# A change to a kernel

A Trainium2 kernel in raw Bass. Each change is traced through the code before it is run; then its result is given, and at the end why.

## The inputs

From the reference program:

~~~python
kernel_name = 'mk_xattn_ffn_d2_seqx_r4_8f49d8'
~~~

The reference program's inputs, by name, type and shape:

~~~text
x: float32 [8, 256, 256]
ctx_768: float32 [8, 256, 192]
mask_BxS_bf1: bool [8, 256]
mask_BxS2_bf1: bool [8, 256]
L0_xattn_Wq: float32 [256, 128]
L0_xattn_Wk: float32 [192, 128]
L0_xattn_Wv: float32 [192, 256]
L0_xattn_W_film_in: float32 [256, 512]
L0_xattn_b_film_in: float32 [512]
L0_xattn_W_film_out: float32 [256, 512]
L0_xattn_b_film_out: float32 [512]
L0_xattn_g_norm_in: float32 [256]
L0_xattn_b_norm_in: float32 [256]
L0_xattn_g_norm_out: float32 [256]
L0_xattn_b_norm_out: float32 [256]
L0_xattn_g_ffn: float32 [256]
L0_xattn_b_ffn: float32 [256]
L0_xattn_W1: float32 [256, 1024]
L0_xattn_b1: float32 [1024]
L0_xattn_W2: float32 [1024, 256]
L0_xattn_b2: float32 [256]
L0_xattn_log_dt: float32 [256]
L0_xattn_A_re: float32 [256, 64]
L0_xattn_A_im: float32 [256, 64]
L0_xattn_C_re: float32 [256, 64]
L0_xattn_C_im: float32 [256, 64]
L0_xattn_D_skip: float32 [256]
L0_xattn_mod_gate: float32 []
L0_ffn_q_nw: float32 [255, 256]
L0_ffn_q_nb: float32 [255]
L0_ffn_q_w1: float32 [256, 256, 16]
L0_ffn_q_b1: float32 [256, 16]
L0_ffn_q_w2: float32 [256, 16, 256]
L0_ffn_q_b2: float32 [256, 256]
L0_ffn_k_nw: float32 [255, 256]
L0_ffn_k_nb: float32 [255]
L0_ffn_k_w1: float32 [256, 256, 16]
L0_ffn_k_b1: float32 [256, 16]
L0_ffn_k_w2: float32 [256, 16, 256]
L0_ffn_k_b2: float32 [256, 256]
L0_ffn_v_nw: float32 [255, 256]
L0_ffn_v_nb: float32 [255]
L0_ffn_v_w1: float32 [256, 256, 16]
L0_ffn_v_b1: float32 [256, 16]
L0_ffn_v_w2: float32 [256, 16, 256]
L0_ffn_v_b2: float32 [256, 256]
L0_ffn_f_nw: float32 [255, 256]
L0_ffn_f_nb: float32 [255]
L0_ffn_f_w1: float32 [256, 256, 16]
L0_ffn_f_b1: float32 [256, 16]
L0_ffn_f_w2: float32 [256, 16, 256]
L0_ffn_f_b2: float32 [256, 256]
L1_xattn_wq: float32 [256, 256]
L1_xattn_bq: float32 [256]
L1_xattn_wk: float32 [192, 256]
L1_xattn_bk: float32 [256]
L1_xattn_wv: float32 [192, 256]
L1_xattn_bv: float32 [256]
L1_xattn_wo: float32 [256, 256]
L1_xattn_bo: float32 [256]
L1_ffn_router_w: float32 [256, 8]
L1_ffn_router_bias: float32 []
L1_ffn_gate_w: float32 [8, 256, 128]
L1_ffn_up_w: float32 [8, 256, 128]
L1_ffn_down_w: float32 [8, 128, 256]
L1_ffn_s_gate_w: float32 [256, 512]
L1_ffn_s_up_w: float32 [256, 512]
L1_ffn_s_down_w: float32 [512, 256]
~~~

## The kernel

This version passes the check below. Parts that the changes do not touch are left out, as marked.

~~~python
from contextlib import ExitStack
import numpy as np
import concourse.bass as bass
from concourse import mybir
ALU = mybir.AluOpType
ACT = mybir.ActivationFunctionType
AX_X = mybir.AxisListType.X
F32 = mybir.dt.float32
BF16 = mybir.dt.bfloat16
I32 = mybir.dt.int32
U8 = mybir.dt.uint8
P = 128
B = 8
S = 256
D = 256
DCTX = 192
CP = DCTX // 2
ST = S // P
DC = D // P
NT = B * ST
# ... lines 21 to 28 left out
NN, NL, LW, DEPTH = 255, 256, 16, 8
# ... lines 30 to 56 left out
def wait_apart(eng, handle, value):
    eng.to_reg(value)
    eng.wait_ge(handle, 1)
    eng.wait_ge(handle, value)
# ... lines 61 to 74 left out
    def mark(self, ins):
        self.n += 1
        ins.then_inc(self.s, 1)
        return self.n
    def wait(self, n=None):
# ... lines 80 to 83 left out
    def wait_apart(self):
        wait_apart(self.eng, self.s, self.base + self.n)
    def end(self):
        assert self.n == self.per, f"the turn has {self.n} steps"
class Core:
    def __init__(self, nc, ctx, dram):
        self.nc, self.ctx, self.dram, self.own = nc, ctx, dram, []
# ... lines 91 to 96 left out
        self.loads = [self.sem("x_loaded"), self.sem("ctx_loaded")]
        self.setup = self.sem("constants_set")
# ... lines 99 to 102 left out
    def sb(self, ctx, name, shape, dt=F32, side="left"):
        return ctx.enter_context(self.nc.sbuf_tensor(name, shape, dt, side=side))
    def shared(self, ctx, name, *parts):
        sizes = [[int(np.prod(shape)) for shape in part] for part in parts]
        whole = self.sb(ctx, name, [P, max(sum(n) for n in sizes)])
        views = []
        for part, n in zip(parts, sizes):
            at = 0
            for shape, k in zip(part, n):
                v = whole[:, at:at + k]
                if len(shape) == 2:
                    v = v.rearrange("p (a b) -> p a b", a=shape[0])
                if len(shape) == 3:
                    v = v.rearrange("p (a b c) -> p a b c", a=shape[0], b=shape[1])
                views.append(v)
                at += k
        return views
    def ps(self, ctx, name, shape, dt=F32):
        return ctx.enter_context(self.nc.psum_tensor(name, shape, dt))
    def sem(self, name):
        handle = self.nc.alloc_semaphore(name=name)
        self.own.append(handle)
        return handle
    def lasting_sem(self, name):
        return self.nc.alloc_semaphore(name=name)
    def phase(self, stage, *args, **kwargs):
        self.own = []
        stage(self, *args, **kwargs)
        self.nc.clear_and_free_semaphores(self.own)
        self.nc.all_engine_barrier()
    def flag(self, name, per=1):
        return Signal(self.sem(name), per)
# ... lines 135 to 145 left out
        def sb(name, shape, dt=F32):
            return core.sb(ctx, "a_" + name, shape, dt)
# ... lines 148 to 194 left out
def first_stage(core, ctx, kr, ki, weights, leaves, tokens):
    nc, dram = core.nc, core.dram
    R = H0 * ST
    HALF = R // 2
    HD = D // 2
    with ExitStack() as own:
        def sb(name, shape, dt=F32):
            return core.sb(own, name, shape, dt)
        def shared(name, *parts):
            return core.shared(own, name, *parts)
# ... lines 205 to 212 left out
        dcr, dci, etop = shared("s4_dC_a_etop", [[HD], [HD]], [[R, TOPK]])
# ... lines 214 to 217 left out
        *tmp, film_t = shared("s4_steps_a_film", [[HD]] * 8, [[DC, D]])
        zr, pair = shared("s4_Z_re_a_pair", [[NCP, HD]], [[HALF, S]])
        zi, xn2, v2 = shared("s4_Z_im_a_third", [[NCP, HD]], [[ST, D], [ST, D]])
        part0, rest = shared("s4_product0_a_rest", [[NA // 2, HD]], [[R, S]])
        part1, prob = shared("s4_product1_a_prob", [[NA // 2, HD]], [[R, S]])
        part = [part0, part1]
        (wr, wi, gr, gi, act1, prod, f_out, spec, yspec, attnT, ctT, x1, xt0, xt1, h, hT, xr,
         out) = shared("s4_tables_a_work",
# ... lines 226 to 236 left out
        st, mv = sb("a_stats", [P, 2, ST, 6]), sb("a_mean_var", [P, 2, ST, 2])
# ... lines 238 to 240 left out
        xnT, qk, score = sb("a_xnT", [P, DC, S]), sb("a_qk", [P, 2, S]), sb("a_score", [P, R, S])
        top = sb("a_top", [P, R, TOPK])
        nmax, einv = sb("a_nmax", [P, R]), sb("a_einv", [P, R])
        pA, pB, pC, pH = (core.ps(own, "a_ps" + n, [P, 2, S]) for n in "ABCH")
        pW = core.ps(own, "a_psW", [P, 4, 2, S])
        pk = pW[0:NA].rearrange("a k h s -> a (k h s)").rearrange("a (d h c) -> a d h c", d=HD, h=2)
        log_in, fields, kdft_in, x_first = (core.sem("s4_" + n) for n in (
            "log_dt_in", "fields_in", "kernel_dft_in", "x_first_in"))
        chain, tables_built, picked = (core.sem("s4_" + n) for n in ("steps", "leaf_tables", "picks"))
        asked, given, g_blank, khalf = (core.sem("s4_" + n) for n in (
            "act_asked", "act_given", "G_blank", "K_half"))
        tables, kdone, kevac, fdone, spectrum_in = (core.sem("s4_" + n) for n in (
            "tables", "k", "k_evac", "f", "spectrum_in"))
        film_set = core.sem("a_film_set")
        sig = core.flag
        masks, bias_cast, bias_rest = (core.sem("a_" + n) for n in ("masks", "bias_cast",
# ... lines 257 to 271 left out
        hT_ps, hT_sb = sig("a_hT_ps"), sig("a_hT_sb")
        up_ps, up_sb = sig("a_up_ps", HC), sig("a_up", HC)
        dn_ps, dn_sb = sig("a_down_ps"), sig("a_down")
        o_var, o_rs, o_sb, done = sig("a_o_var"), sig("a_o_rstd"), sig("a_o"), sig("a_done")
# ... lines 276 to 282 stand in the diff
            return (ksb[NA * q:NA * (q + 1)].rearrange("a (h d) c -> a h d c", h=2)[:, :, d],
                    pk[:, d, :, 2 * q:2 * q + 2].rearrange("a d h c -> a h d c"))
        with nc.Block() as block:
            @block.sync
            def _(sp):
# ... lines 288 to 304 left out
            def _(pool):
                do = Chain(pool, core.sem("a_pool_steps"))
                wide = [P, ST, D]
                def factors(f):
                    q, n = slice(f * ST, (f + 1) * ST), ST
# ... lines 310 to 317 left out
                def next_factors(n):
                    reached_apart(pool, n_var, n)
                    q = slice(n * ST, (n + 1) * ST)
                    do(standard_factors(core, pool, do, tokens.factor[:, q], n_hold[:],
                                        tokens.mv[:, q, 1]))
# ... lines 323 to 334 left out
                def root(n, var, rs, i):
                    reached_apart(pool, var, i)
                    do(rstd_of(pool, do, rstd[:, n, :], mv[:, n, :, 1], half[:, 0:ST]))
                    do(pool.tensor_tensor(off[:, n, :], mv[:, n, :, 0], rstd[:, n, :], ALU.mult))
                    pool.tensor_scalar(off[:, n, :], off[:, n, :], -1.0, None, ALU.mult
                                       ).then_inc(rs.s, 1)
# ... lines 341 to 366 left out
                def step(i):
# ... lines 368 to 371 left out
                    if has(z):
# ... lines 373 to 376 left out
                        root(1, o_var, o_rs, z)
                        reached(pool, o_sb, z)
                        do(pool.tensor_tensor(out[:], out[:], g_out[:].unsqueeze(1)
                                              .to_broadcast(wide), ALU.mult))
# ... lines 381 to 387 stand in the diff
                        pool.tensor_tensor(f_out[:, :, D:2 * D], f_out[:, :, D:2 * D],
                                           xn[m % SLOTS][:], ALU.add).then_inc(xt_pre.s, 1)
                        reached(pool, spec_sb, m)
                        pool.wait_ge(spectrum_in, 2)
# ... lines 392 to 428 left out
                for i in STEPS[1:]:
                    step(i)
            @block.scalar
            def _(act):
                def bias_parts():
# ... lines 434 to 436 left out
                    for r in (slice(32, 64), slice(64, 65)):
# ... lines 438 to 467 left out
                def projected(f):
                    reached(act, xT_ps, f)
                    act.activation(xnT[:], pA[:], ACT.Copy).then_inc(xT_sb.s, 1)
# ... lines 471 to 581 left out
            def _(dve):
                do = Chain(dve, chain)
                def stats(buffer, mean_var, tiles, src, signal):
# ... lines 585 to 622 left out
                def pairs_of(b):
                    reached(dve, taken, b)
                    for n in range(2):
                        q = slice(n * HALF, (n + 1) * HALF)
# ... lines 627 to 632 left out
                def step(i):
                    m, b, e, z = i, i + 1, i - 1, i - 2
                    if has(e):
# ... lines 636 to 644 left out
                        stats(st[:, 0], mv[:, 0], range(ST), lambda t: x_e[:, t, :], h_var)
                    if has(z):
# ... lines 647 to 651 left out
                        stats(st[:, 1], mv[:, 1], range(ST), lambda t: xr[:, t, :], o_var)
# ... lines 653 to 655 left out
                    if has(m):
# ... lines 657 to 663 left out
                                pW[:, t, 0, :], ALU.mult, ALU.mult))
                        do.wait()
                        dve.tensor_tensor(x1[:], x1[:], pW[:, 0:2, 1, :], ALU.add
# ... lines 667 to 673 stand in the diff
                            eight(b, r)
                            take(r, range(R))
                        eight(b, 3)
# ... lines 677 to 685 left out
                def next_stats(n):
                    reached(dve, done, n)
                    released(dve, n_var, n)
                    for t in range(ST):
                        do.mark(dve.bn_stats(n_st[:, t, :], core.x[:, n * ST + t, :]))
                    do.wait_apart()
                    for t in range(ST):
                        last = dve.bn_aggr(tokens.mv[:, n * ST + t, :], n_st[:, t, :])
                    last.then_inc(n_var.s, 1)
                def x_stats(f):
                    stats(x_st, x_mv, range(f * ST, (f + 1) * ST), lambda t: core.x[:, t, :], x_var)
# ... lines 697 to 814 left out
            def _(pe):
# ... lines 816 to 825 left out
                def values(f, g):
                    at = f * S + g * P
# ... lines 828 to 876 left out
                def step(i):
# ... lines 878 to 950 left out
                    if has(f):
# ... lines 952 to 956 left out
                        for c in range(DC):
                            pe.matmul(pB[:, 0, :], wq[:, c, :], xnT[:, c, :], start=(c == 0),
# ... lines 959 to 968 left out
                    if has(f):
# ... lines 970 to 973 left out
                        for t in range(ST):
                            for n in range(H0):
                                r = slice(DH0 * n, DH0 * (n + 1))
                                q = slice(DH0 * n, DH0 * n + 1)
# ... lines 978 to 984 left out
                    if has(m):
# ... lines 986 to 990 left out
                        for t in range(ST):
                            for part in range(2):
                                for k in range(2):
                                    last = pe.matmul(pA[:, t, :],
                                                     idft[:, k, part, t * P:(t + 1) * P],
                                                     yspec[:, part, k * D:(k + 1) * D],
                                                     start=(part == 0 and k == 0),
                                                     stop=(part == 1 and k == 1))
# ... lines 999 to 1004 left out
                for i in STEPS:
                    step(i)
def standard_factors(core, pool, do, out, hold, var):
    do(rstd_of(pool, do, out, var, core.minus_half[:]))
    do(pool.tensor_tensor(hold, var, out, ALU.mult))
    do.mark(pool.tensor_tensor(hold, hold, out, ALU.mult))
    do.wait_apart()
    do(pool.tensor_scalar(hold, hold, D / (D - 1), None, ALU.mult))
    do.mark(pool.tensor_tensor(hold, hold, core.plus_half[:], ALU.pow))
# ... lines 1014 to 1019 stand in the diff
        self.factor = core.sb(ctx, "token_factor", [P, NT])
class Norms:
    def __init__(self, core, ctx, name, kinds, tiles=ST):
        self.core, self.kinds, self.tiles = core, kinds, tiles
        self.st = core.sb(ctx, name + "_stats", [P, tiles, 6])
        self.mv = core.sb(ctx, name + "_mean_var", [P, kinds, tiles, 2])
        self.rstd = core.sb(ctx, name + "_rstd", [P, kinds, tiles])
        self.half = core.sb(ctx, name + "_minus_half", [P, tiles])
        self.var = core.flag(name + "_var", kinds)
        self.rs = core.flag(name + "_rs", kinds)
    def stats(self, dve, do, n, src):
        for t in range(self.tiles):
            do.mark(dve.bn_stats(self.st[:, t, :], src(t)))
        do.wait_apart()
        for t in range(self.tiles):
            last = dve.bn_aggr(self.mv[:, n, t, :], self.st[:, t, :])
        last.then_inc(self.var.s, 1)
    def root(self, pool, do, i, n):
        reached_apart(pool, self.var, i, n + 1)
        rstd_of(pool, do, self.rstd[:, n, :], self.mv[:, n, :, 1], self.half[:]
                ).then_inc(self.rs.s, 1)
    def normal(self, dve, i, n, dst, src):
        reached(dve, self.var, i, n + 1)
        reached(dve, self.rs, i, n + 1)
        for t in range(self.tiles):
            last = dve.tensor_scalar(dst[:, t, :], src(t), self.mv[:, n, t, 0:1],
                                     self.rstd[:, n, t:t + 1], ALU.subtract, ALU.mult)
        return last
GROUP = 8
NG8 = NL // GROUP
PAIRS8 = NG8 // 2
UNITS = NT + NG8 - 1
# ... lines 1052 to 1063 left out
class Leaves:
    def __init__(self, core, ctx):
        self.path = core.sb(ctx, "leaf_path", [P, 2, NL], BF16)
        self.table = core.sb(ctx, "leaf_table", [P, 2, NG8 + 1], BF16)
        self.tri = core.sb(ctx, "earlier_rows", [P, P], BF16)
        self.unit_leaf = core.sb(ctx, "unit_leaf", [P, NG8])
        self.group_no = core.sb(ctx, "group_no", [P, NG8])
# ... lines 1071 to 1074 left out
        self.ints = core.sb(ctx, "leaf_ints", [P, 2 + 4 + NT + 2 * NG8], I32)
        self.power = core.sb(ctx, "word_powers", [P, WORDS], I32)
        self.bit = core.sb(ctx, "word_bits", [P, WORDS])
    def build(self, pool, do):
        do(pool.memset(self.path[:], 0.0))
        for level in range(DEPTH):
            nodes = 1 << level
            for c in range(1 if level < DEPTH - 1 else 2):
                for half, sign in enumerate((-1.0, 1.0)):
                    here = self.path[:, c, :].rearrange("p (a h i) -> p a h i", a=nodes, h=2)
                    here = here[:, :, half, :]
                    do(pool.affine_select(
                        out=here, in_=here, compare_op=ALU.not_equal, fill=sign,
# ... lines 1088 to 1090 left out
        for h in range(2):
            here = self.table[:, h, 0:NG8]
# ... lines 1093 to 1098 left out
        do(pool.affine_select(out=self.tri[:], in_=self.tri[:], compare_op=ALU.is_gt, fill=0.0,
                              base=0, pattern=[[1, P]], channel_multiplier=-1))
# ... lines 1101 to 1103 left out
        here = self.bit[:]
        do(pool.memset(here, 1.0))
        do(pool.affine_select(out=here, in_=here, compare_op=ALU.is_ge, fill=0.0, base=0,
                              pattern=[[-WORD, WORDS]], channel_multiplier=1))
        do(pool.affine_select(out=here, in_=here, compare_op=ALU.is_ge, fill=0.0, base=WORD - 1,
                              pattern=[[WORD, WORDS]], channel_multiplier=-1))
        n = 0
        for width, step, base, by_row in ((2, P, 0, 1), (4, NL, 0, 0), (NT, P, 0, 1),
                                          (NG8, 1, 0, 0), (NG8, P, 0, 1)):
# ... lines 1113 to 1116 left out
    def convert(self, dve, do):
        n = 2 + 4 + NT
        units = self.ints[:, n + NG8:n + 2 * NG8]
        do.mark(dve.tensor_copy(self.table[:, :, NG8], self.ints[:, 0:2]))
# ... lines 1121 to 1124 left out
        do.mark(dve.tensor_copy(self.group_no[:], self.ints[:, n:n + NG8]))
# ... lines 1126 to 1131 left out
class GroupWeights:
    def __init__(self, core, ctx):
        self.w1 = core.sb(ctx, "leaf_w1", [P, DC, NG8 * P])
        self.w2 = core.sb(ctx, "leaf_w2", [P, NG8 * D])
        self.b1 = core.sb(ctx, "leaf_b1", [P, 4, NG8])
# ... lines 1137 to 1141 left out
    def load_pair(self, sp, f, pair):
        at = (f * PAIRS8 + pair) * P
        rows = self.rows[at:at + P]
# ... lines 1145 to 1149 left out
    def load_biases(self, sp):
        for f in range(4):
            at = f * PAIRS8 * P
            rows = self.rows[at:at + PAIRS8 * P, DC * GH:DC * GH + 2]
            sp.dma_start(self.b1[:, f, :].rearrange("p (g c) -> p g c", c=2),
                         rows.rearrange("(g p) c -> p g c", p=P)).then_inc(self.b1_in, 16)
class Places:
    def __init__(self, core, ctx, nf):
        self.groups = core.sb(ctx, f"groups{nf}", [P, nf, NT, NG8], BF16)
        self.earlier = core.sb(ctx, f"earlier_groups{nf}", [P, nf, NT + 1, NG8], BF16)
class Routing:
    NF = 3
    ITEMS = B + 2 * B
    def __init__(self, core, ctx, tokens, leaves, places, rows, leaf_i, nw, xnT, banks):
        self.core, self.tokens, self.leaves = core, tokens, leaves
        self.places, self.rows, self.leaf_i, self.nw, self.xnT = places, rows, leaf_i, nw, xnT
# ... lines 1166 to 1172 stand in the diff
        self.psT = psX[0][:].rearrange("p (c s) -> p c s", c=DC)
        self.psG = psX[1][:, 0:ST * (NG8 + 1)].rearrange("p (t g) -> p t g", t=ST)
        self.psL, self.psS = ([b[:].rearrange("p (c s) -> p c s", c=2) for b in part]
                              for part in (psL, psS))
        self.loaded = [core.sem(f"r_loaded{f}") for f in range(self.NF)]
        (self.ready, self.var, self.rs, self.norm, self.T_ps, self.T_sb, self.L_ps, self.side_sb,
         self.S_ps, self.leaf_sb, self.G_ps, self.G_sb, self.routed, self.leaves_known) = (
            core.sem("r_" + n) for n in ("ready", "var", "factor_out", "norm", "T_ps", "T_sb", "L_ps",
# ... lines 1181 to 1185 left out
    def sync(self, sp):
        dram = self.core.dram
        for n, f in enumerate("qkv"):
            sp.dma_start(self.nw[:, n, :, :], dram[f"L0_ffn_{f}_nwT"]
                         .rearrange("(c p) n -> p c n", p=P)).then_inc(self.loaded[n], 16)
            nbs = dram[f"L0_ffn_{f}_nb"].rearrange("(n a) -> n a", a=1)
            sp.dma_start(self.nb[:, n, 0:1], nbs[0:P]).then_inc(self.loaded[n], 16)
# ... lines 1193 to 1202 stand in the diff
    def act_find(self, act, n):
        act.wait_ge(self.S_ps, n + 1)
        if n >= 2:
# ... lines 1206 to 1208 left out
    def act(self, act):
        for i in range(self.ITEMS + 1):
            if i < B:
                self.act_turned(act, i)
# ... lines 1213 to 1234 stand in the diff
                                     ALU.subtract, ALU.mult)
        last.then_inc(self.norm, 1)
    def dve_sides(self, dve, n):
        f = self.item(n)[1]
        nb = self.nb
        if n == 0 or n == B or n == B + 1:
            dve.wait_ge(self.loaded[f], 16 * 3)
            for c, k in enumerate((P, self.MASKED)):
# ... lines 1243 to 1248 left out
        for c, k in enumerate((P, self.MASKED)):
# ... lines 1250 to 1252 left out
    def dve_take(self, dve, do, n):
# ... lines 1254 to 1256 left out
        at = slice(b * ST, (b + 1) * ST)
        do.mark(dve.tensor_copy(groups[:, f, at, :], self.psG[:, :, 0:NG8]))
        dve.tensor_copy(self.rows[:, at, leaf_at(f)], self.psG[:, :, NG8]).then_inc(self.G_sb, 1)
# ... lines 1260 to 1284 left out
    def pe_logits(self, pe, n):
# ... lines 1286 to 1291 left out
        for c, k in enumerate((P, self.MASKED)):
            for d in range(DC):
                last = pe.matmul(self.psL[n % 2][0:k, c, :], self.nw[:, f, d, c * P:c * P + k],
                                 self.xnT[:, b, d, :], start=(d == 0), stop=(d == DC - 1))
        last.then_inc(self.L_ps, 1)
    def pe_follow(self, pe, n):
# ... lines 1298 to 1300 left out
        for h in range(2):
            for c, k in enumerate((P, self.MASKED)):
# ... lines 1303 to 1315 left out
class LeafBiases:
# ... lines 1317 to 1319 left out
        self.core, self.leaf_i = core, leaf_i
# ... lines 1321 to 1323 left out
    def gather(self, pool, b):
        n = b % self.SLOTS
        for f in range(3):
            for t in range(ST):
                pool.indirect_dma_start(
                    self.slots[n][:, f, t, :], None, self.core.dram["group_b2"],
                    bass.IndirectOffsetOnAxis(self.leaf_i[:, b * ST + t, f:f + 1], 0)
# ... lines 1331 to 1336 left out
class LastBiases:
    def __init__(self, core, leaf_i, weights):
        self.core, self.leaf_i, self.weights = core, leaf_i, weights
        self.added = core.lasting_sem("last_biases_added")
    def pool_ahead(self, pool):
        for t in range(NT):
            pool.indirect_dma_start(
                self.core.x[:, t, :], None, self.core.dram["group_b2"],
                bass.IndirectOffsetOnAxis(self.leaf_i[:, t, 3:4], 0),
                compute_op=ALU.add).then_inc(self.added, 16)
    def sync_ahead(self, sp):
        self.weights.load(sp)
# ... lines 1349 to 1355 stand in the diff
            return core.sb(own, f"{name}_{n}", shape, dt)
        run = [sb(f"start{n}", [P, NG8 // 2 + NG8]) for n in range(2)]
# ... lines 1358 to 1368 stand in the diff
        psX, psH = ([core.ps(own, f"{name}_ps{w}{n}", [P, 512]) for n in range(2)] for w in "XH")
        psY = [core.ps(own, f"{name}_psY{n}", [P, 512]) for n in range(3)]
        psZ = core.ps(own, f"{name}_psZ", [P, 512])
        counted, count_in, ranked, steps_at, words_ps, words_in = (
            core.sem(f"{name}_{n}") for n in ("counted", "count_in", "ranked", "steps_at", "words_ps",
                                              "words_in"))
        slots_in, chain = core.sem(name + "_slots_in"), core.sem(name + "_steps")
        placed = [core.sem(f"{name}_placed{f}") for f in range(nf)]
        tile_in = [core.sem(f"{name}_tile_in{n}") for n in range(RING)]
        stored = [core.sem(f"{name}_stored{t}") for t in range(NT)]
        x_ps, x_sb, w_sb, h_ps, h_act, h_sb, y_ps, y_sb, blank, token_in = (
            core.sem(f"{name}_{n}") for n in ("x_ps", "x_sb", "w_sb", "h_ps", "h_act", "h_sb",
                                              "y_ps", "y_sb", "blank", "token_in"))
        route = None
        if tokens:
            route = Routing(core, own, tokens, leaves, places, rows, leaf_i, nw, xnT,
                            (psX, psH, psY[1:3]))
        pair_base = weights.loads
        weights.loads += nf
# ... lines 1388 to 1391 left out
        def last_unit(t):
            return min(t + NG8 - 1, UNITS - 1)
# ... lines 1394 to 1398 left out
        def read_later(eng, found, f, u):
            if f == 0 and u == LATER:
                for k in range(1, nf):
                    found.append(read_words(eng, k))
        def next_group(eng, found, f, u, group):
            if u == 0:
                return 0
            at = u - 1
            bit = eng.alloc_register(f"{name}_bit{f}_{u}")
            here = eng.alloc_register(f"{name}_group{f}_{u}")
            eng.reg_alu(bit, found[f][at // WORD], at % WORD, ALU.logical_shift_right)
            eng.reg_alu(bit, bit, 1, ALU.bitwise_and)
            eng.reg_add(here, group, bit)
            return eng.snap(here, min_val=max(0, u - NT + 1), max_val=min(u, NG8 - 1))
        with nc.Block() as block:
            @block.gpsimd
            def _(pool):
                def place(f):
                    pool.wait_ge(slots_in, f + 1)
                    if route:
                        pool.wait_ge(route.norm, B)
                        pool.wait_ge(route.G_sb, route.ITEMS if f else B)
                    for t in range(NT):
                        pool.indirect_dma_start(
                            core.sorted_x[first + f],
                            bass.IndirectOffsetOnAxis(slot_i[:, f, t:t + 1], 0),
                            rows[:, t, 0:width(first + f)], None).then_inc(placed[f], 16)
                def give_back(f):
                    for t in range(NT):
                        pool.wait_ge(token_in, f * NT + t + 1)
                        pool.wait_ge(y_sb, no(f, last_unit(t)) + 1)
# ... lines 1430 to 1443 stand in the diff
                    give_back(f)
                for t in range(NT):
                    pool.wait_ge(stored[t], 16 * nf)
            @block.sync
            def _(sp):
                def tile(f, t):
                    n = f * NT + t
                    if t == 0:
                        sp.wait_ge(placed[f], 16 * NT)
                    if n >= RING:
                        sp.wait_ge(x_ps, n - RING + 1)
                        sp.wait_ge(token_in, n - RING + 1)
                    sp.dma_start(xs[n % RING][:, 0:width(first + f)],
                                 core.sorted_x[first + f][t * P:(t + 1) * P, :]
                                 ).then_inc(tile_in[n % RING], 16)
# ... lines 1459 to 1466 left out
                for t in range(RING):
                    tile(0, t)
                for f in range(nf):
                    for t in range(RING, NT):
                        tile(f, t)
                    if f + 1 < nf:
                        for j in range(EARLY):
                            pair(f + 1, j)
                        for t in range(RING):
                            tile(f + 1, t)
                        for j in range(EARLY, PAIRS8):
# ... lines 1478 to 1480 left out
            def _(act):
# ... lines 1482 to 1490 left out
                def fetch(f, u, g):
                    if u < NG8 and u % 2 == 0:
# ... lines 1493 to 1497 left out
                    act.activation(w1[n % 3][:], weights.w1[:, :, bass.ds(g * P, P)], ACT.Copy
                                   ).then_inc(w_sb, 1)
                def activate(f, u, g):
# ... lines 1501 to 1504 left out
                    act.activation(act_h[n % 2][:], psH[n % 2][:, 0:P],
                                   ACT.Gelu if gelu else ACT.Relu,
                                   bias=weights.b1[:, first + f, bass.ds(g, 1)]
# ... lines 1508 to 1519 left out
                for n, (f, u) in enumerate(order):
# ... lines 1521 to 1527 left out
                    elif u + 3 >= UNITS and f + 1 < nf:
                        turned(f + 1, u + 3 - UNITS)
            @block.vector
            def _(dve):
                do = Chain(dve, chain)
                LOW = NG8 // 2
                here = at[:].rearrange("p t g -> p (t g)")
                def starts(f, k):
                    if k == 0:
                        dve.wait_ge(counted, f + 1)
                        dve.tensor_copy(run[0][:, LOW + 1:], psZ[:, 0:NG8 - 1]
                                        ).then_inc(count_in, 1)
                        dve.wait_ge(count_in, f + 1)
                    for n in ((0, 1), (2, 3, 4))[k]:
                        old, new = run[n % 2], run[1 - n % 2]
                        by = 1 << n
                        do(dve.tensor_tensor(new[:, LOW:], old[:, LOW:],
                                             old[:, LOW - by:LOW - by + NG8], ALU.add))
# ... lines 1546 to 1561 left out
                def slots(f, k):
                    if k == 0:
                        dve.wait_ge(ranked, f + 1)
                        ranks = psZ if f else psY[0]
                        do(dve.tensor_tensor(at[:], ranks[:].rearrange("p (t g) -> p t g", g=NG8),
                                             run[1][:, LOW:].unsqueeze(1)
                                             .to_broadcast([P, NT, NG8]), ALU.add))
                        do(dve.tensor_tensor(here, here, places.groups[:, f]
                                             .rearrange("p t g -> p (t g)"), ALU.mult))
                    else:
                        do(dve.tensor_reduce(slot[:, f, :], at[:], AX_X, ALU.add))
                        dve.tensor_copy(slot_i[:, f, :], slot[:, f, :]).then_inc(slots_in, 1)
# ... lines 1574 to 1577 left out
                def rank_later(f, u):
                    if f or nf == 1:
# ... lines 1580 to 1591 left out
                        if u == at_u + 6:
                            slots(k, 1)
                        if u == at_u + 12:
                            pack(k)
# ... lines 1596 to 1603 stand in the diff
                    n = no(f, u)
                    dve.wait_ge(h_act, n + 1)
                    if n >= 2:
                        dve.wait_ge(y_ps, n - 1)
                    dve.scalar_tensor_tensor(hT[n % 2][:], xT[:, DC, bass.ds(g * -P + u * P, P)],
# ... lines 1609 to 1624 stand in the diff
                if route:
                    route.dve_first(dve, do)
                    for i in range(route.ITEMS + 2):
                        if i + 2 < B:
# ... lines 1629 to 1663 left out
                order = [(f, u) for f in range(nf) for u in range(UNITS)]
                for n, (f, u) in enumerate(order):
# ... lines 1666 to 1673 left out
                    elif u + 3 >= UNITS and f + 1 < nf:
# ... lines 1675 to 1679 left out
            def _(pe):
                def turn(f, t):
                    n = f * NT + t
                    pe.wait_ge(tile_in[n % RING], 16 * (n // RING + 1))
                    if n >= 2:
                        pe.wait_ge(x_sb, n - 1)
                    for c in range(DC):
                        pe.transpose(psX[n % 2][:, c * P:(c + 1) * P],
                                     xs[n % RING][:, c * P:(c + 1) * P], core.ident[:])
                    pe.transpose(psX[n % 2][:, DC * P:(DC + 1) * P],
                                 xs[n % RING][:, leaf_at(first + f):leaf_at(first + f) + 1]
# ... lines 1691 to 1798 left out
def token_attention(core, leaves, weights, places, rows, leaf_i, biases):
    nc, dram = core.nc, core.dram
    MASKED, SLOTS4 = 127, 4
    with ExitStack() as own:
        def sb(n, shape, dt=F32):
            return core.sb(own, "t_" + n, shape, dt)
# ... lines 1805 to 1819 left out
        loaded, ready = core.sem("t_loaded"), core.sem("t_ready")
        qkv_in = [core.sem(f"t_qkv_in{n}") for n in range(SLOTS4)]
        whole = core.sem("t_qkv_whole")
        qk_ps, qk_sb = ([core.sem(f"t_{w}{n}") for n in "qk"] for w in ("ps_", "sb_"))
        (s_ps, max_sb, p_sb, pT_ps, pT_sb, o_ps, y_sb, kept, yT_ps, yT_sb, l_ps, side_sb,
         f_ps, leaf_sb, g_ps, g_sb) = (
            core.sem("t_" + n) for n in ("s_ps", "max_sb", "p_sb", "pT_ps", "pT_sb",
                                         "o_ps", "y_sb", "y_kept", "yT_ps", "yT_sb", "l_ps",
                                         "side_sb", "f_ps", "leaf_sb", "g_ps", "g_sb"))
        mchain, ychain, cchain = (core.sem("t_dve_" + n) for n in ("max", "y", "count"))
        QKV = 3 * 16
        with nc.Block() as block:
            @block.sync
            def _(sp):
# ... lines 1834 to 1853 left out
            def _(pool):
# ... lines 1855 to 1859 left out
            def _(act):
# ... lines 1861 to 1895 left out
            def _(dve):
# ... lines 1897 to 1905 left out
                def result(b):
# ... lines 1907 to 1909 left out
                    for t in range(ST):
                        here = rows[:, b * ST + t, 0:D]
# ... lines 1912 to 1940 left out
                def take(b):
                    do = Chain(dve, cchain, b, 3)
                    dve.wait_ge(g_ps, b + 1)
                    at = slice(b * ST, (b + 1) * ST)
                    do.mark(dve.tensor_copy(places.groups[:, 0, at, :], psG[:, :, 0:NG8]))
                    dve.tensor_copy(rows[:, at, leaf_at(3)], psG[:, :, NG8]).then_inc(g_sb, 1)
# ... lines 1947 to 1979 left out
            def _(pe):
# ... lines 1981 to 2079 left out
        def sb(n, shape):
            return core.sb(ctx, "c_" + n, shape, side="right")
# ... lines 2082 to 2102 left out
def second_attention(core, weights, last, ahead):
    nc, dram = core.nc, core.dram
    PAIRS = H1 // 2
    with ExitStack() as own:
        def sb(n, shape, dt=F32):
            return core.sb(own, "c_" + n, shape, dt)
        wq, wk, wv, wo, bq, bk, bv, bo = weights.buffers
        loaded, N_LOADS = weights.loaded, weights.LOADS
        xn, xnT = sb("xn", [P, ST, D]), sb("xnT", [P, DC, S])
# ... lines 2112 to 2123 left out
        ready, blank = core.sem("c_ready"), core.sem("c_blank")
        fetched = [core.sem(f"c_fetched{b}") for b in range(B)]
# ... lines 2126 to 2134 left out
        nchain, dchain, pchain = (core.sem("c_" + n) for n in ("dve_norm", "dve", "pool"))
        READY = 1 + 4
        with nc.Block() as block:
            @block.sync
            def _(sp):
# ... lines 2140 to 2147 left out
            def _(pool):
# ... lines 2149 to 2155 left out
                def front_root(b):
                    do = Chain(pool, pchain, b, 1)
                    reached(pool, norms.var, b)
                    rstd_of(pool, do, norms.rstd[:, 0, :], norms.mv[:, 0, :, 1], norms.half[:]
                            ).then_inc(norms.rs.s, 1)
# ... lines 2161 to 2186 left out
            def _(act):
                def turned_x(b):
                    reached(act, xT_ps, b)
                    act.activation(xnT[:], psY[0][:], ACT.Copy).then_inc(xT_sb.s, 1)
# ... lines 2191 to 2232 left out
            def _(dve):
                def rows_of(b):
                    return lambda t: core.x[:, b * ST + t, :]
                def statistics(b):
# ... lines 2237 to 2245 left out
                    last.then_inc(norms.var.s, 1)
# ... lines 2247 to 2288 left out
                for t in v:
                    dve.memset(t[:], 0.0).then_inc(blank, 1)
                dve.memset(top[:], 0.0).then_inc(blank, 1)
                dve.wait_ge(blank, 3)
                for t in v:
                    dve.memset(t[:, :, :, SUM_ROW:SUM_ROW + 1], 1.0).then_inc(blank, 1)
                statistics(0)
                normalise(0)
                dve.wait_ge(blank, 5)
# ... lines 2298 to 2334 left out
            def _(pe):
# ... lines 2336 to 2344 left out
                def value_product(b):
# ... lines 2346 to 2348 left out
                    for g in range(ST):
                        for k in range(2):
                            at = b * S + g * P
# ... lines 2352 to 2354 left out
                def head_product(out, w, src, n, signal):
                    for c in range(2):
                        at = (2 * n + c) * P
# ... lines 2358 to 2513 left out
MT = 4
MS = MT * P
# ... lines 2516 to 2521 left out
        def sb(n, shape, dt=F32):
            return core.sb(ctx, "m_" + n, shape, dt)
# ... lines 2524 to 2547 left out
def moe(core, weights):
    nc, dram = core.nc, core.dram
    TURNS = B * S // MS
    with ExitStack() as own:
        def sb(n, shape, dt=F32):
            return core.sb(own, "m_" + n, shape, dt)
        gate, up, down, router, bias, lower = weights.buffers
        loaded, N_LOADS = weights.loaded, weights.LOADS
        xn, xnT = sb("xn", [P, MT, D]), sb("xnT", [P, DC, MS])
# ... lines 2557 to 2568 left out
        ready = core.sem("m_ready")
        sig = core.flag
        norm, t_ps, t_sb, r_ps, cen, exps, weights, shared, out_sb = (
# ... lines 2572 to 2575 left out
        stored = core.sem("m_stored")
        nchain, dchain, pchain = core.sem("m_dve_norm"), core.sem("m_dve"), core.sem("m_pool")
        DVE_STEPS, POOL_STEPS = 21, 1
        out = dram["out"].rearrange("b (t p) d -> p (b t) d", p=P)
        with nc.Block() as block:
            @block.sync
            def _(sp):
                with sp.Fori(0, TURNS) as i:
                    reached(sp, out_sb, i)
                    sp.dma_start(out[:, bass.ds(i * MT, MT), :], acc[:]).then_inc(stored, 16)
                sp.wait_ge(stored, 16 * TURNS)
            @block.gpsimd
            def _(pool):
# ... lines 2589 to 2595 left out
            def _(act):
# ... lines 2597 to 2618 left out
            def _(dve):
# ... lines 2620 to 2669 left out
                def step(i, b):
                    do = Chain(dve, dchain, i, DVE_STEPS)
                    product(i, 0)
                    for u in range(NU):
# ... lines 2674 to 2679 left out
                        if u == NH - 1:
                            reached(dve, d_ps, i, NH)
                            dve.wait_ge(stored, 16 * i)
                            dve.tensor_tensor(acc[:], psX[:], core.x[:, bass.ds(i * MT, MT), :],
                                              ALU.add).then_inc(shared.s, 1)
# ... lines 2685 to 2706 left out
            def _(pe):
# ... lines 2708 to 2762 left out
def program(nc, dram):
    with ExitStack() as ctx:
        core = Core(nc, ctx, dram)
        leaf_i = core.sb(ctx, "leaf_rows", [P, NT, 4], I32)
        with ExitStack() as tables:
            leaves = Leaves(core, tables)
            tokens = TokenFactors(core, tables)
# ... lines 2770 to 2774 left out
            with ExitStack() as ffn:
                weights = GroupWeights(core, ffn)
                rows = core.sb(ffn, "token_rows", [P, NT, XW])
                with ExitStack() as gathered:
                    with ExitStack() as placing:
                        places = Places(core, placing, 3)
                        biases = LeafBiases(core, gathered, leaf_i)
                        core.phase(group_products, "gq", 0, 3, leaves, weights, places, rows,
                                   biases, tokens=tokens, leaf_i=leaf_i)
# ... lines 2784 to 2862 left out
~~~

## The check

Each version is built for the chip and then run in the instruction-level simulator with its race detector on. The run must end, and the outputs must be finite and agree with the reference within bounds. A version can fail by a data race, a semaphore race, a deadlock, NaN or inf, wrong values, a read of memory that it has not written, or a refusal by the build. The simulator fills memory that was never written with NaN and refuses most reads of bytes that still belong to an earlier tile.

## Change 1, to the kernel above

~~~diff
--- before.py
+++ after.py
@@ -276,7 +276,7 @@
         n_var = sig("a_next_var")
         def has(n):
             return 0 <= n < B
-        STEPS = range(-2, B + 3)
+        STEPS = range(-2, B + 2)
         scale = float(DH0) ** -0.5
         def k_part(n, q):
             d = slice(n * HD // 2, (n + 1) * HD // 2)
@@ -381,7 +381,7 @@
                         pool.tensor_tensor(x_z, x_z, out[:], ALU.add).then_inc(done.s, 1)
                     if ST <= i + 3 < B:
                         factors(i + 3)
-                    if 0 <= i - 4 < B - 1:
+                    if 0 <= i - 4 < NEXT:
                         next_factors(i - 4)
                     if has(m):
                         reached(pool, fout_sb, m)
@@ -667,7 +667,7 @@
                                           ).then_inc(x1_sb.s, 1)
                     if ST <= i + 3 < B:
                         x_stats(i + 3)
-                    if 0 <= i - 3 < B - 1:
+                    if 0 <= i - 3 < NEXT:
                         next_stats(i - 3)
                     if has(b):
                         for r in (1, 2):
@@ -1014,6 +1014,7 @@
     do.wait_apart()
     do(rstd_of(pool, do, hold, hold, core.minus_half[:]))
     return pool.tensor_tensor(out, out, hold, ALU.mult)
+NEXT = B - 2
 class TokenFactors:
     def __init__(self, core, ctx):
         self.mv = core.sb(ctx, "token_mean_var", [P, NT, 2])
@@ -1166,7 +1167,7 @@
         def sb(n, shape, dt=F32):
             return core.sb(ctx, "r_" + n, shape, dt)
         self.nb = sb("nb", [P, self.NF, 2])
-        self.st, self.hold = sb("stats", [P, ST, 6]), sb("hold", [P, ST])
+        self.st, self.hold = sb("stats", [P, NT - NEXT * ST, 6]), sb("hold", [P, ST])
         self.side = [sb(f"side{n}", [P, 2, S], BF16) for n in range(2)]
         self.leaf = [sb(f"leaf{n}", [P, 2, S], BF16) for n in range(2)]
         psX, psL, psS = banks
@@ -1193,10 +1194,12 @@
             sp.dma_start(self.nb[0:self.MASKED, n, 1:2], nbs[P:NN]).then_inc(self.loaded[n], 16)
     def pool(self, pool):
         do = Chain(pool, self.core.sem("r_pool"))
-        q = slice((B - 1) * ST, NT)
-        wait_apart(pool, self.var, 1)
-        standard_factors(self.core, pool, do, self.tokens.factor[:, q], self.hold[:],
-                         self.tokens.mv[:, q, 1]).then_inc(self.rs, 1)
+        for b in range(NEXT, B):
+            q = slice(b * ST, (b + 1) * ST)
+            wait_apart(pool, self.var, b - NEXT + 1)
+            standard_factors(self.core, pool, do, self.tokens.factor[:, q], self.hold[:],
+                             self.tokens.mv[:, q, 1]).then_inc(self.rs, 1)
+            pool.wait_ge(self.rs, b - NEXT + 1)
     def act_turned(self, act, b):
         act.wait_ge(self.T_ps, b + 1)
         act.activation(self.xnT[:, b], self.psT, ACT.Copy).then_inc(self.T_sb, 1)
@@ -1213,22 +1216,23 @@
             if i:
                 self.act_find(act, i - 1)
     def dve_first(self, dve, do):
-        mv, last_b = self.tokens.mv, (B - 1) * ST
-        for t in range(ST):
-            do.mark(dve.bn_stats(self.st[:, t, :], self.core.x[:, last_b + t, :]))
-        do.wait_apart()
-        for t in range(ST):
-            last = dve.bn_aggr(mv[:, last_b + t, :], self.st[:, t, :])
-        last.then_inc(self.var, 1)
         self.dve_normal(dve, 0)
         self.dve_normal(dve, 1)
+        mv = self.tokens.mv
+        for t in range(NEXT * ST, NT):
+            do.mark(dve.bn_stats(self.st[:, t - NEXT * ST, :], self.core.x[:, t, :]))
+        do.wait_apart()
+        for t in range(NEXT * ST, NT):
+            last = dve.bn_aggr(mv[:, t, :], self.st[:, t - NEXT * ST, :])
+            if t % ST == ST - 1:
+                last.then_inc(self.var, 1)
         self.leaves.convert(dve, do)
         do(dve.memset(self.places.earlier[:, :, 0, :], 0.0))
         do(dve.tensor_copy(self.rows[:, :, TOKEN], self.leaves.token_no[:]))
     def dve_normal(self, dve, b):
-        if b == B - 1:
-            dve.wait_ge(self.var, 1)
-            dve.wait_ge(self.rs, 1)
+        if b >= NEXT:
+            dve.wait_ge(self.var, b - NEXT + 1)
+            dve.wait_ge(self.rs, b - NEXT + 1)
         for n in range(b * ST, (b + 1) * ST):
             last = dve.tensor_scalar(self.rows[:, n, 0:D], self.core.x[:, n, :],
                                      self.tokens.mv[:, n, 0:1], self.tokens.factor[:, n:n + 1],
@@ -1349,7 +1353,7 @@
 def group_products(core, name, first, nf, leaves, weights, places, rows, beside, gelu=False,
                    tokens=None, leaf_i=None):
     nc = core.nc
-    RING, EARLY = 4, 3
+    RING, EARLY = 6, 3
     HALF_K = 0.5 * (P - 1)
     with ExitStack() as own:
         def sb(n, shape, dt=F32):
@@ -1358,11 +1362,16 @@
         reach, below = sb("reach", [P, NG8]), sb("below", [P, 2, NG8])
         passed, step = sb("passed", [P, 2]), sb("step", [P, nf])
         words = sb("words", [1, WORDS, nf], I32)
-        at, slot = sb("at", [P, NT, NG8]), sb("slot", [P, nf, NT])
+        slot = sb("slot", [P, nf, NT])
         slot_i, token_i = sb("slot_i", [P, nf, NT], I32), sb("token_i", [P, nf, NT], I32)
         xs = [sb(f"x{n}", [P, XW]) for n in range(RING)]
         xT, nw = core.shared(own, f"{name}_xT", [[DC + 1, NT * P]], [[3, DC, NN]])
-        y, xnT = core.shared(own, f"{name}_y", [[NT * D]], [[B, DC, S]])
+        if nf > 1:
+            y0, y1, xnT, at = core.shared(own, f"{name}_y", [[NT * D], [NT * D]],
+                                          [[B, DC, S], [NT, NG8]])
+            ys = [y0, y1]
+        else:
+            ys, xnT, at = [sb("y", [P, NT * D])], None, sb("at", [P, NT, NG8])
         w1 = [sb(f"w1_{n}", [P, DC, P]) for n in range(3)]
         act_h = [sb(f"act{n}", [P, P]) for n in range(2)]
         hT = [sb(f"hT{n}", [P, P]) for n in range(2)]
@@ -1430,14 +1439,13 @@
                         pool.indirect_dma_start(
                             core.results[first + f],
                             bass.IndirectOffsetOnAxis(token_i[:, f, t:t + 1], 0),
-                            y[:, t * D:(t + 1) * D], None).then_inc(stored[t], 16)
+                            ys[f % 2][:, t * D:(t + 1) * D], None).then_inc(stored[t], 16)
                 if route:
                     route.pool(pool)
-                place(0)
                 for f in range(nf):
-                    if f + 1 < nf:
-                        place(f + 1)
-                    else:
+                    place(f)
+                for f in range(nf):
+                    if f + 1 == nf:
                         if route:
                             pool.wait_ge(route.leaves_known, 1)
                         beside.pool_ahead(pool)
@@ -1596,8 +1604,6 @@
                 def token(f, t):
                     n = f * NT + t
                     dve.wait_ge(tile_in[n % RING], 16 * (n // RING + 1))
-                    if f:
-                        dve.wait_ge(stored[t], 16 * f)
                     dve.tensor_copy(token_i[:, f, t:t + 1], xs[n % RING][:, TOKEN:TOKEN + 1]
                                     ).then_inc(token_in, 1)
                 def leaf_only(f, u, g):
@@ -1609,16 +1615,16 @@
                                              leaves.unit_leaf[:, bass.ds(g, 1)], act_h[n % 2][:],
                                              ALU.is_equal, ALU.mult).then_inc(h_sb, 1)
                 def clear(f, t):
-                    if f:
-                        dve.wait_ge(stored[t], 16 * f)
-                    dve.memset(y[:, t * D:(t + 1) * D], 0.0).then_inc(blank, 1)
+                    if f > 1:
+                        dve.wait_ge(stored[t], 16 * (f - 1))
+                    dve.memset(ys[f % 2][:, t * D:(t + 1) * D], 0.0).then_inc(blank, 1)
                 def add(f, u, g):
                     n = no(f, u)
                     dve.wait_ge(y_ps, n + 1)
                     if n:
                         dve.wait_ge(y_sb, n)
                     dve.wait_ge(blank, f * NT + tile_needed(u) + 1)
-                    here = y[:, bass.ds(g * -D + u * D, D)]
+                    here = ys[f % 2][:, bass.ds(g * -D + u * D, D)]
                     dve.tensor_tensor(here, psY[n % 3][:, 0:D], here, ALU.add).then_inc(y_sb, 1)
                 for r in run:
                     do(dve.memset(r[:], 0.0))
~~~

### Trace

1. Hunks in order.
   - `STEPS` ends at B+1 (last i=9, was 10).
   - `next_factors` and `next_stats` are bounded by `NEXT`.
   - `NEXT = B - 2` = 6.
   - `Routing.st` is [P,4,6].
   - `Routing.pool` loops over b=6,7 with `rs` waits.
   - `dve_first` normalises 0 and 1 first, then does statistics for tiles 12..15, with two `var` increments.
   - `dve_normal` waits for b>=6.
   - `RING` goes from 4 to 6.
   - `y` becomes `ys=[y0,y1]` for nf>1; `at` moves into the shared buffer.
   - `place(f)` for all f is issued before any `give_back`.
   - `token` loses its `stored` wait.
   - `clear` waits only for f>1, at 16*(f-1).
   - `add` and the scatter use `ys[f % 2]`.

2. Shortened STEPS: does any printed work need i=10? `next_factors(i-4)` with i-4<6 runs at i=4..9, and `next_stats(i-3)` at i=3..8. `z=i-2` reaches 7 at i=9, so `done` for batch 7 is still produced. In the old code i=10 served `next_factors(6)` only, as far as the printed lines go. `n_var` is set for n=0..5 and consumed for n=0..5. Counts agree.

3. Routing statistics. Tiles 12..15 use `st[:, 0..3]`, in bounds at size 16-12=4. Four bn_stats are marked, then `do.wait_apart()`, then four bn_aggr. `var` rises at t=13 to 1 and at t=15 to 2, both from the Vector engine in order. Pool waits 1 for b=6 and 2 for b=7. `mv` and `factor` for batches 0..5 come from the first stage, and 6 and 7 are filled here under the same names.

4. Is `hold` overwritten too soon on Pool? The last instruction of `standard_factors` reads `hold` and increments `rs`. `pool.wait_ge(self.rs, b - NEXT + 1)` waits for 1 before b=7 writes `hold`, and `out` is a different column. `dve_normal(6)` waits var 1 and rs 1; `dve_normal(7)` waits 2 and 2. `dve_first` increments both `var` values before these normals, so there is no cycle.

5. Ring of 6. Tile n waits `x_ps` and `token_in` at n-5. For slot 4: n=4, 10, 16 need `tile_in[4]` at 16, 32, 48, matching `16 * (n // RING + 1)`. Each reload follows the consumers of the previous load, which themselves waited for its full count. Last n=47: slot 5, count 128, the eighth load (5, 11, ..., 47). No mixing of increments here.

6. Shared buffer, in fp32 elements: y0 is 0..4095, y1 4096..8191, `xnT` B*DC*S = 4096 so 0..4095, `at` 512 at 4096..4607, that is, over y1 tiles 0 and 1. Is `at` live when y1 is cleared? `slots(k,·)` for k=1,2 runs in `rank_later`, which is guarded by `if f or nf == 1`, so during f=0. It is read by `tensor_reduce` through `do`, which waits. The f=1 preparation branch begins at `u + 3 >= UNITS`, u=44. `clear` and `slots` are both Vector work. The exact `at_u` and the calls of `clear` are left out, so nothing printed shows an overlap. For nf=1, `at` and `y` are own tensors, and `xnT` is None, needed only with `tokens`.

7. Do all places before `give_back(0)` deadlock? `place(1)` and `place(2)` wait `slots_in` 2 and 3, produced by Vector during f=0. The f=0 work there needs no `stored`: `clear(0)` has no wait, `clear(1)` has none now, `token` none. SP's tile(1,t) waits `placed[1]`, which Pool issues without needing f=0's scatter. No cycle is visible.

8. Data reuse of y: f=2 uses y0 again. `clear(2,t)` waits `stored[t]` >= 16, meant to say that the f=0 scatter of tile t has read y0. Scatter reads y1 for f=1, and `token_i[:, f]` is separate per f, so dropping the wait in `token` exposes no bytes.

9. Which increments can meet `stored[t] >= 16`? Scatter 0 of tile t adds 16 to `stored[t]`, and scatter 1 adds another 16 to the same semaphore. Is scatter 1 ordered after scatter 0's completion? Before the change, `token(1,t)` and `clear(1,t)` both waited `16 * f` = 16, and `give_back(1)` waits `token_in` and `y_sb` that follow them. Now take t=0. Pool's `give_back(1)` waits `token_in` >= 17 and `y_sb` >= no(1,31)+1. `add(1,·)` needs `blank` from `clear(1,0)`, which has no `stored` wait. `token(1,0)` needs only `tile_in`, which leads to `placed[1]`, issued before scatter 0. None of these contains completion of scatter 0.

10. Could Pool itself close it? `give_back` goes from the `token_in` and `y_sb` waits directly to `indirect_dma_start`. The only Pool wait on `stored` is `16 * nf` after all passes. Queue order does not help: the Trainium skill's DMA page, under why a DMA increments by 16, says that two DMAs in flight sharing one semaphore can fill each other's count, since the engines complete independently. It also says DMAs through one engine are not ordered at completion.

11. Is the waiting side ahead of or beside scatter 1? `clear(2,0)` has no wait tying it before scatter 1 is issued. Scatter 1 of tile 0 may go after unit 31 of f=1, while preparation for f=2 in the printed branch starts near unit 44. So with both outstanding, 16 can be, say, 10 increments of scatter 0 and 6 of scatter 1. The same holds for every t. The wait can then pass with part of y0 tile t unread, leaving the memset of y0 unordered with that read.
 The final wait of 48 is a full total and is sound. The middle one is a partial count over two unordered sources.

12. Space: one more y buffer adds 16 KiB per partition, `at` returns 2 KiB, and two more x tiles add 2*XW*4 bytes. The total cannot be formed, as many allocations are left out. The passing first stage may be the larger one.

13. Weighing: the routing, ring and placement changes close. The intermediate wait on `stored[t]` in `clear(2,t)` lost the order between scatters 0 and 1, by structure on every schedule. The direct fault is in the semaphore, and the y0 data hazard follows from it. Forecast: a semaphore race is reported. Lesser risks are space and the unseen timing of `at`.

Verdict before the run: it fails with a semaphore race (chance of passing: 15 in 100).

### Result

The version failed with a semaphore race.

~~~text
SemaphoreRace: DVE (I-12354) waits for semaphore $143 gq_stored0 >= 16, which can be met by Pool (I-5026) (incremented it to 16) and also by Pool (I-5106) (incremented it to 32): on hardware the wait may pass after either.
~~~

## Trying a fix

Steps 9 to 11 found it. I-12354 is the Vector wait in `clear(2, 0)`, `16 * (f - 1)` = 16; Pool's I-5026 and I-5106 are tile 0's scatters of passes 0 and 1, raising `gq_stored0` to 16 and 32. The repair tried here is to order scatter 1 after scatter 0's completion, without putting `clear(1, t)` back behind it.

~~~diff
--- before.py
+++ after.py
@@ -1437,4 +1437,6 @@
                         pool.wait_ge(token_in, f * NT + t + 1)
                         pool.wait_ge(y_sb, no(f, last_unit(t)) + 1)
+                        if f:
+                            pool.wait_ge(stored[t], 16 * f)
                         pool.indirect_dma_start(
                             core.results[first + f],
~~~

Scatter f of a tile is now issued only after all earlier scatters of that tile are counted, so 16 in `clear(2, t)` can come from scatter 0 alone. Pool issued those scatters itself, so the new wait needs nothing still ahead of it and closes no cycle. No semaphore or buffer is added. The remaining risk is a fault hidden by the first, likely over the shared bytes of `at` and `y1`, whose timing is partly left out. Chance of passing: 85 in 100.

The patched version passed the check.

The pass confirms that the Pool wait closes the semaphore race and that no second fault hid behind it in the simulator; the patched version was not run on a chip. The patch cures the fault. An order between the two scatters is not the only repair. With one semaphore per tile for each `y` buffer, only scatters 0 and 2 would raise the one that `clear(2, t)` waits on, and scatter 2 follows that wait through `blank` and `y_sb`. The patch gives up the overlap of one tile's successive scatters, while both `y` buffers and the early `clear(1, t)` stay. At f=2 the wait for 32 is more than `clear(2, t)` needs. The run did not test the change's other hunks singly.

## Why change 1 failed

A wait for a partial count is sound when every increment it does not count is ordered after the wait, or after the increments it counts. The passing kernel met this because `token` and `clear` waited `16 * f`, and each later scatter followed them through `token_in` and `y_sb`.

By the Trainium skill's DMA page, a chip could clear y0 before its scatter has read it; not run.

The trace in hindsight. Step 9 decided it, step 10 ruled out Pool's own waits and queue order, and step 11 followed the memset of y0. Recounted and agreeing: last ring count 128 for tile 47, `xnT` 4096 elements, `at` at 4096..4607, late branch from u=44, `token_in` 17. Step 6 rested on left-out lines for `at_u` and the calls of `clear`; step 12 left the space total open and guessed about the first stage. The run shows that the build accepted the space, and the patched version passes with both the layout of `at` and the ring of 6 kept. The trace named no second fault, and the run of the patched version showed none.

To carry over. When a change drops or relaxes a wait, as doubling a buffer often does, find each semaphore that is still waited on for part of its total and list every increment of it. Check that each increment that the wait does not count is ordered after the wait or after the increments that it counts.
